# A change to a kernel

A Trainium2 kernel in raw Bass. Each change is traced through the code before it is run; then its result is given, and at the end why.

## The inputs

The reference program's inputs, by name, type and shape:

~~~text
x: float32 [2, 512, 128]
cond_1024: float32 [2, 128]
L0_cond_wi: float32 [128, 128]
L0_cond_ni: float32 [128]
L0_cond_wf: float32 [128, 128]
L0_cond_nf: float32 [128]
L0_cond_wg: float32 [128, 128]
L0_cond_ng: float32 [128]
L0_cond_wo: float32 [128, 128]
L0_cond_no_: float32 [128]
L0_cond_gn: float32 [128]
L0_cond_wm1: float32 [1024, 128]
L0_cond_nm1: float32 [128]
L0_cond_wm2: float32 [128, 512]
L0_cond_nm2: float32 [512]
L0_cond_wa0: float32 [128, 128]
L0_cond_na0: float32 [128]
L0_cond_wa1: float32 [1152, 128]
L0_cond_na1: float32 [128]
L0_cond_wa2: float32 [128, 576]
L0_cond_na2: float32 [576]
L0_cond_wa3: float32 [768, 128]
L0_cond_ba3: float32 [768]
L0_cond_na3: float32 [128]
L0_cond_wr: float32 [768]
L0_cond_wa4: float32 [768, 768]
L0_cond_ba4: float32 [768]
L0_cond_na4: float32 [768]
L1_cond_Wqkv: float32 [128, 384]
L1_cond_Wproj: float32 [128, 128]
L1_cond_bproj: float32 [128]
L1_cond_W1: float32 [128, 512]
L1_cond_b1: float32 [512]
L1_cond_W2: float32 [512, 128]
L1_cond_b2: float32 [128]
L1_cond_g1: float32 [128]
L1_cond_be1: float32 [128]
L1_cond_g2: float32 [128]
L1_cond_be2: float32 [128]
L1_cond_Wada: float32 [128, 768]
L1_cond_bada: float32 [768]
~~~

## The kernel

This version passes the check below. Parts that the changes do not touch are left out, as marked.

~~~python
from contextlib import ExitStack
import numpy as np
import concourse.bass as bass
import concourse.mybir as mybir
FP32 = mybir.dt.float32
BF16 = mybir.dt.bfloat16
ALU = mybir.AluOpType
ACT = mybir.ActivationFunctionType
AX = mybir.AxisListType
P = 128
B = 2
L = 512
D = 128
NT = L // P
H = 16
HD = D // H
MLP = 4 * D
ADA = 576
ADAC = -(-ADA // P)
OUT6 = 6 * D
OC = OUT6 // P
MAGIC = 12582912.0
CLIP = 1e-5
BF16_ONES = 1.0 + 2.0 ** -9 - 2.0 ** -16
BIG = -1e30
def _spans(*items):
    at, out = 0, {}
    for name, width in items:
        out[name] = (at, at + width)
        at += width
    return out, at
CW, CW_N = _spans(("wa0", D), ("wa1", 2 * ADA), ("wa2", ADAC * D), ("wa3", OUT6))
MW, MW_N = _spans(("wi", D), ("wf", D), ("wg", D), ("wo", D), ("wm1", 2 * MLP), ("wm2", MLP))
LW, LW_N = _spans(("Wada", OUT6), ("Wqkv", 3 * D), ("Wproj", D), ("W1", MLP), ("W2", MLP), ("Wqk0", 2 * D))
CR, CR_N = _spans(("c", D), ("na0", D), ("na1", D), ("na2", ADAC * P), ("na3", D), ("sel", 2 * P))
BR, BR_N = _spans(("ni", D), ("nf", D), ("ng", D), ("gn", D), ("no", D), ("nm1", D), ("nm2", MLP),
                  ("ba4", OUT6), ("bproj", D), ("b2", D))
CC, CC_N = _spans(("cT", B), ("g", 2), ("be", 2), ("b1", 4), ("bada", 4),
                  ("ba3", OC), ("wr", OC), ("na4", OC))
R1, R1_N = _spans(("bgate", 2 * D))
KC, KC_N = _spans(("ident", P), ("pickLo", P), ("pickHi", P), ("maskQlo", P), ("maskQhi", P // 2),
                  ("maskKlo", P // 2), ("maskKhi", P), ("count", 16), ("kone", 1))
W4_ROUND = (0, 1, 2, 5)
W4_STEPS = (3, 4)
MAIN = ["wi", "wf", "wg", "wo", "wm1", "wm2"]
WCOL = {n: i for i, n in enumerate(["wa0", "wa1", "wa2", "wa3", "wi", "wf", "wg", "wo", "wm1", "wm2", "wa4"])}
WCOUNT = {"wa0": D * D, "wa1": 2 * ADA * D, "wa2": D * ADA, "wa3": OUT6 * D, "wi": D * D, "wf": D * D,
          "wg": D * D, "wo": D * D, "wm1": 2 * MLP * D, "wm2": D * MLP, "wa4": OUT6 * OUT6}
Q_PART = [0, 0, 0, 1, 2, 1]
K_PART = [1, 2, 0, 0, 0, 1]
SROWS = HD * len(Q_PART)
XROWS = SROWS + 3
ROWS = P // 2
HG = 4
NG = H // HG
HH = H // 2
PICKED = 2
HP = 2 * PICKED
QK_SCALE = (HD ** -0.5, 1.0)
S_ITEMS = [(0, 0, 2), (0, 2, 2), (1, 0, 2), (1, 2, 2)] + [(qt, j, 1) for qt in (2, 3) for j in (0, 2, 1, 3)]
N_GROUPS = B * NG
MAXIMA_AT = 3
def _rotation():
    order = []
    for n in range(N_GROUPS + 1):
        for i in range(len(S_ITEMS)):
            if n < N_GROUPS:
                order.append((n, i))
            if i == MAXIMA_AT and n >= 1:
                order.append((n - 1, "maxima"))
    return order
USES = _rotation()
NUMBER = {what: k for k, what in enumerate(USES)}
SCORES = [sum(i != "maxima" for _, i in USES[:k + 1]) for k in range(len(USES))]
S_BANKS = (4, 5, 7)
ATT_BANKS = (7, 2)
PROJ_BANKS = (4, 3)
XHAT_BANKS = (5, 6)
W1_BANKS = ((7, 4, 5, 0), (2, 3, 0, 2))
W2_BANKS = (1, 4)
E_OLD = {1: 3, 5: 4}
E_NEW = {7: 0, 9: 1, 11: 2}
PV_AT = {6: (0, 1, 3), 10: (2,)}
PV_SLOTS = {0: 2, 1: 4, 3: 4, 2: 5}
SEMAPHORES = [
    "atT_pe", "atT_ready", "at_pe", "attn_ready", "biased", "c_gate", "c_mean", "c_sq", "c_sum", "c_mx", "c_mxb", "s3_pe", "c_mm", "c_q", "c_root", "c_row",
    "c_scale", "c_ssq", "c_tr", "c_xq", "consts_set", "dve_seq", "fT_pe", "fT_ready", "g_ready",
    "gate_pe", "gated", "gelu_ready", "h_ready", "half_ready", "hrow_pe", "inv_ready", "ld_bcast", "ld_col",
    "ld_const", "ld_l1", "ld_mainw", "ld_rows", "ld_x", "ln_bias", "ln_root", "xhat_mid", "ln_var", "low_ready", "m_dq", "m_mean", "m_mm",
    "m_q", "m_q_act", "m_root", "m_ssq", "m_tr", "m_xq", "main_magic", "main_ready", "main_rounded", "masks_ready",
    "minv_ready", "mod_copied", "mod_pe", "mod_ready", "mx_ready", "niT_pe", "ni_ready", "nm_copied", "nm_hi", "nm_left", "nm_mid", "nm_ready", "o_ready",
    "p_ready", "par_ready", "part0", "part1", "part2", "pr_pe", "prod_ready", "pv_pe", "pv_ready", "qk_pe",
    "rest_ready", "picks_init", "picks_ready", "picked_pe", "picked_act", "picked_dve", "s_pe", "s_used", "sg_ready", "sig_ready", "silu_c", "st_pe", "stack_init", "stored", "ug_ready",
    "uhT_pe", "uh_raw", "uh_ready", "uh_ready_act", "v_ones", "v_pe", "v_ready", "w1_pe", "w2_pe", "w4_magic", "w4_ready",
    "w4_rounded", "wm1_pe", "wm2_pe", "wsum_ready", "wtot_pe", "x2_ready", "xh_ready", "xh_ready_dve", "xhatT_pe",
    "xhat_ready", "xmT_ready", "y_ready",
]
def build(nc, x, cond_w, wa4, cond_rows, main_w, l1_w, bcast_rows, cols, rows1, consts, out):
    with ExitStack() as ctx:
        def allocator(stack):
            return lambda name, shape, dt=FP32: stack.enter_context(nc.sbuf_tensor(name, shape, dt))
        ps = ctx.enter_context(nc.psum_tensor("ps", [P, 8 * 512], FP32))
        def bank(i, n=1):
            return ps[:, i * 512:(i + n) * 512]
        sb = allocator(ctx)
        k_f = sb("k_f", [P, KC_N])
        k_b = sb("k_b", [P, KC_N], BF16)
        ones = sb("ones", [P, P])
        unused = sb("unused", [P, 3])
        mhalf = sb("mhalf", [P, 8])
        lw = sb("lw", [P, LW_N])
# ... lines 112 to 129 left out
        QS = [sb(f"QS{b}", [P, HH, L], BF16) for b in range(B)]
        KS = [sb(f"KS{b}", [P, HH, L], BF16) for b in range(B)]
# ... lines 132 to 153 left out
        wsum = mt("wsum", [P, 16])
        wmean = mt("wmean", [P, 16])
        whalf = mt("whalf", [P, 2, 16])
        wraw = mt("wraw", [P, 16])
        winv = mt("winv", [P, 16])
        modraw = mt("modraw", [P, 4 * B])
        gates = mt("gates", [P, 2, B, D])
# ... lines 161 to 164 left out
        cwq = ct("cwq", [P, CW_N], BF16)
        w4 = ct("w4", [P, OC, OUT6])
        w4q = ct("w4q", [P, OC, OUT6], BF16)
        cu = ct("cu", [B, OUT6])
        cq = ct("cq", [B, OUT6])
        cy = ct("cy", [B, OUT6])
        cg = ct("cg", [B, OUT6])
        yc = ct("yc", [P, OC, B])
        gc = ct("gc", [P, OC, B])
        uc = ct("uc", [P, OC, B])
        sqc = ct("sqc", [P, 2, OC, B])
        colv = ct("colv", [P, 12, B])
        cxq = ct("cxq", [P, OC, B], BF16)
        cs = ct("cs", [B, 6, 8])
        dq4 = ct("dq4", [P, B])
# ... lines 180 to 196 left out
        PT = [sb("PT0", [P, 5, 1024])]
# ... lines 198 to 202 left out
        S = {n: ctx.enter_context(nc.semaphore(n)) for n in SEMAPHORES}
        ld_cw = [ctx.enter_context(nc.semaphore(f"ld_cw{i}")) for i in range(4)]
        q_stacked, k_stacked, nm_stacked = ([ctx.enter_context(nc.semaphore(f"{n}_stacked{i}")) for i in range(2)]
                                            for n in ("q", "k", "nm"))
        ld_w4 = [ctx.enter_context(nc.semaphore(f"ld_w4{i}")) for i in range(2)]
        ident = k_f[:, slice(*KC["ident"])]
        ident_b = k_b[:, slice(*KC["ident"])]
        def k_of(name, rows):
            return k_b[rows, slice(*KC[name])]
        def half_rows(j, n=ROWS):
            first = j // 2 * ROWS
            return slice(first, first + n)
        def slot_head(g, j):
            return g * 2 + j % 2
        def tok(t, n=D):
            return slice(t * n, (t + 1) * n)
        def tiles(b):
            return slice(b * NT, (b + 1) * NT)
        def over_tiles(v):
            return v.unsqueeze(1).to_broadcast([P, NT, v.shape[-1]])
        def brow_of(name):
            return brow[:, slice(*BR[name])]
        def crow_of(name, n=None):
            a, z = CR[name]
            return crow[:, a:z if n is None else a + n]
        def par_of(b, i):
            return over_tiles(par[:, b, i * D:(i + 1) * D])
        def cs_of(k, i, j=1):
            return cs[:, k, i:i + j]
        def mean_of(name, p=P):
            return wmean[0:p, WCOL[name]:WCOL[name] + 1]
        def weights(name, c=None):
            a, z = (CW if name in CW else MW)[name]
            n = {"wa2": D, "wm2": D}.get(name, z - a)
            return (cwq if name in CW else mwq)[:, a + (c or 0) * n:a + (c or 0) * n + n]
        COND = [(D, 1, "na0", "wa0", D, 0), (D, 1, "na1", "wa1", 2 * ADA, 1), (ADA, ADAC, "na2", "wa2", D, 0),
                (D, 1, "na3", "wa3", OUT6, 1), (OUT6, OC, "na4", "wa4", OUT6, 0)]
        V3, M_RMS, R_RMS, S_NA, M_NA, R_NA, MX_P, MX, GUARD, STEP, INV, S_RMS = range(12)
        def colv_of(i):
            return colv[:, i, :]
        def over_chunks(v):
            return v.unsqueeze(1).to_broadcast([P, OC, B])
        def ccol_of(name):
            return ccol[:, slice(*CC[name])]
        block = ctx.enter_context(nc.Block())
        def stack_parts(queue, b, i, wanted=range(3)):
            stack, parts, done = ((QS[b], Q_PART, q_stacked[b]), (KS[b], K_PART, k_stacked[b]))[i]
            skip = HP if b == 0 else 0
            for want in wanted:
                queue.wait_ge((S["part0"], S["part1"], S["part2"])[want], 2 * b + i + 1)
                for slot in [s for s, p in enumerate(parts) if p == want]:
                    for half in range(2):
                        first = half * ROWS + slot * HD
                        queue.dma_start(stack[first:first + HD, skip:, :],
                                        part[b][i][want][half * ROWS + skip * HD:(half + 1) * ROWS, :]
                                        ).then_inc(done, 16)
        @block.sync
        def _(sp):
            sp.dma_start(crow[:, :], cond_rows).then_inc(S["ld_rows"], 16)
            for i, name in enumerate(("wa0", "wa1", "wa2", "wa3")):
                sp.dma_start(cw[:, slice(*CW[name])], cond_w[:, slice(*CW[name])]).then_inc(ld_cw[i], 16)
                if i == 0:
                    sp.dma_start(k_f[:, :], consts).then_inc(S["ld_const"], 16)
                    sp.dma_start(ccol[:, :], cols).then_inc(S["ld_col"], 16)
            sp.dma_start(xs[:, :, :], x.rearrange("p (t d) -> p t d", d=D)).then_inc(S["ld_x"], 16)
# ... lines 268 to 293 left out
        def _(pool):
# ... lines 295 to 300 left out
            def root(r, v):
                return nc.gpsimd.tensor_tensor(r, v, mhalf[0:v.shape[0], 0:v.shape[-1]], ALU.pow)
            def low(dst, src, name):
                c = WCOL[name]
                nc.gpsimd.tensor_scalar(dst, src, whalf[:, 1, c:c + 1], None, ALU.is_lt).then_inc(S["low_ready"], 1)
            def c_root(n, k):
                pool.wait_ge(S["c_mean"], n + 1)
                root(cs_of(k, 2), cs_of(k, 1)).then_inc(S["c_root"], 1)
            c_root(0, 0)
            nc.gpsimd.memset(picks[:, :, :, :, :].bitcast(FP32), 0.0).then_inc(S["picks_init"], 1)
            c_root(1, 1)
            pool.wait_ge(S["half_ready"], 2)
            for name in ("wa2", "wa3"):
                a, z = CW[name]
                low(cwq[:, a:z], cw[:, a:z], name)
            c_root(2, 2)
            c_root(3, 3)
            pool.wait_ge(S["half_ready"], 3)
            for c in W4_STEPS:
                low(w4q[:, c, :], w4[:, c, :], "wa4")
# ... lines 321 to 383 left out
            def split_maxima(n):
                nm = negmax[n % 2][:, :, :].rearrange("p t (a h) -> p t a h", a=2)
                left = nmrest[:, :, :].rearrange("p t (a h) -> p t a h", a=2)
                pt = nmpart[n % 2]
                pool.wait_ge(S["s_used"], len(S_ITEMS) * (n + 1))
                nc.gpsimd.tensor_copy(pt[:, :, :, 0, :], nm).then_inc(S["nm_hi"], 1)
                pool.wait_ge(S["nm_hi"], n + 1)
# ... lines 391 to 405 left out
        def _(act):
            def magnitudes(src, name, c=0):
                nc.scalar.activation(junk[:, 0:src.shape[-1]], src, ACT.Abs,
                                     accum_out=wsum[:, WCOL[name] + c:WCOL[name] + c + 1]
                                     ).then_inc(S["wsum_ready"], 1)
            def load_table(fn, i):
                nc.scalar.activation(unused[:, i:i + 1], ones[:, 0:1], fn)
# ... lines 413 to 452 left out
            def round4(c):
                nc.scalar.activation(w4[:, c, :], w4[:, c, :], ACT.Copy, bias=MAGIC, scale=winv[:, 10:11]
                                     ).then_inc(S["w4_magic"], 1)
                act.wait_ge(S["w4_magic"], W4_ROUND.index(c) + 1)
                nc.scalar.activation(w4q[:, c, :], w4[:, c, :], ACT.Copy, bias=-MAGIC).then_inc(S["w4_rounded"], 1)
            act.wait_ge(S["inv_ready"], 1)
            round4(W4_ROUND[0])
            round4(W4_ROUND[1])
# ... lines 461 to 471 left out
            for i, name in enumerate(MAIN):
                a, z = MW[name]
                act.wait_ge(S["inv_ready"], 2 if i < 4 else 3)
                nc.scalar.activation(mw[:, a:z], mw[:, a:z], ACT.Copy, bias=MAGIC, scale=winv[:, WCOL[name]:WCOL[name] + 1]
                                     ).then_inc(S["main_magic"], 1)
# ... lines 477 to 485 left out
            def squares(src, b, stage, width=D, ts=range(NT)):
                ring = 4 if width == D else 2
                for t in ts:
                    old = ssqs[0] - (ring - 1 if width == D or ssqs[0] > 4 * B * NT else 0)
                    if old > 0:
                        act.wait_ge(S["m_ssq"], old)
                    at = ssqs[0] % ring * width
                    nc.scalar.activation(junk[:, at:at + width], src(t), ACT.Square,
                                         accum_out=ssq[b][:, stage, t:t + 1]).then_inc(S["m_ssq"], 1)
                    ssqs[0] += 1
            def to_columns(dst, src, n):
                act.wait_ge(S["m_tr"], n + 1)
                nc.scalar.activation(dst, src, ACT.Copy, bias=-MAGIC).then_inc(S["m_xq"], 1)
# ... lines 499 to 501 left out
            def gate(b, j):
                act.wait_ge(S["m_mm"], 3 * b + j + 1)
                act.wait_ge(S["m_dq"], b + 1)
                for t in range(NT):
                    ins = nc.scalar.activation(fg[b][:, j, t, :], bank(4 * b + (3, 0, 1)[j])[:, tok(t)], ACT.Sigmoid,
                                               scale=dq[b][:, j, t:t + 1])
                ins.then_inc(S["sig_ready"], 1)
# ... lines 509 to 539 left out
            def quantise(b, stage, dst):
                act.wait_ge(S["minv_ready"], B * (stage - 1) + b + 1)
                for t in range(NT // 2, NT):
                    nc.scalar.activation(dst[:, t, :], dst[:, t, :], ACT.Copy, bias=MAGIC,
                                         scale=minv[b][:, 0, t:t + 1]
                                         ).then_inc(S["uh_ready_act" if stage == 4 else "m_q_act"], 1)
            for b in range(B):
                quantise(b, 2, u3[b][:, 0, :, :])
            def centre(b, n, done):
                act.wait_ge(S["ln_bias"], n)
                for t in range(b * NT, b * NT + NT):
                    ins = nc.scalar.activation(xhat[:, t, :], xs[:, t, :], ACT.Identity, bias=nbias[:, t:t + 1],
                                               scale=rstd[:, t:t + 1])
                ins.then_inc(done, 1)
# ... lines 554 to 583 left out
            def modulate_columns(b, i):
                act.wait_ge(S["xhatT_pe"], B * i + b + 1)
                src = bank((1, XHAT_BANKS[b])[i])
                nc.scalar.activation(xmT[b][:, :], src, ACT.Identity, bias=scol[:, i, b:b + 1],
                                     scale=gcol[:, i, b:b + 1]).then_inc(S["xmT_ready"], 1)
            def columns_of_attention(b):
                act.wait_ge(S["atT_pe"], b + 1)
                nc.scalar.activation(xmT[b][:, :], bank(ATT_BANKS[b]), ACT.Copy).then_inc(S["atT_ready"], 1)
# ... lines 592 to 595 left out
            def picked(g, low, i, n, bk):
                act.wait_ge(S["picked_pe"], n)
                if i == 0:
                    ins = nc.scalar.activation(QS[0][:, slot_head(g, low), :], bank(bk), ACT.Copy)
                else:
                    ins = nc.scalar.activation(KS[0][:, slot_head(g, low), :], bank(bk), ACT.Identity,
                                               bias=k_f[:, KC["kone"][0]:KC["kone"][1]])
                ins.then_inc(S["picked_act"], 1)
# ... lines 604 to 624 left out
            def exp_slot(n, s):
                if s == 0 and n >= 2:
                    act.wait_ge(S["pv_pe"], n - 1)
                use = 5 * n + s
                act.wait_ge(S["st_pe"], use + 1)
                nc.scalar.activation(PT[n % 2][:, s, :], bank(2 * (use % 2), 2), ACT.Exp
                                     ).then_inc(S["p_ready"], 1)
            def copy_values(n):
                act.wait_ge(S["pv_pe"], n + 1)
                if n >= 2:
                    act.wait_ge(S["at_pe"], n - 1)
                nc.scalar.activation(pvs[n % 2][:, :], bank(6), ACT.Copy).then_inc(S["pv_ready"], 1)
            def copy_maxima(n):
                k = NUMBER[n, "maxima"]
                act.wait_ge(S["s_pe"], k + 1)
                if n >= 2:
                    act.wait_ge(nm_stacked[n % 2], 32 * (n // 2))
                nc.scalar.activation(nmT[n % 2][:, :], bank(S_BANKS[k % 3])[0:3 * HG, 0:L // 2].bitcast(BF16), ACT.Copy
                                     ).then_inc(S["nm_copied"], 1)
# ... lines 644 to 662 left out
            def gelu(b):
                for c in range(MLP // P):
                    act.wait_ge(S["w1_pe"], 4 * b + c + 1)
                    nc.scalar.activation(hid[b][:, c * L:(c + 1) * L], bank(W1_BANKS[b][c]), ACT.Gelu,
                                         bias=ccol[:, CC["b1"][0] + c:CC["b1"][0] + c + 1]
                                         ).then_inc(S["gelu_ready"], 1)
# ... lines 669 to 672 left out
        def _(dve):
            seq = [0]
            def then(ins):
                seq[0] += 1
                ins.then_inc(S["dve_seq"], 1)
                dve.wait_ge(S["dve_seq"], seq[0])
            def later(ins):
                seq[0] += 1
                ins.then_inc(S["dve_seq"], 1)
            def settle():
                dve.wait_ge(S["dve_seq"], seq[0])
            V = nc.vector
            def means(first, n, total, i):
                cols = slice(first, first + n)
                a = KC["count"][0]
                dve.wait_ge(S["wtot_pe"], total)
                if first == 10:
                    then(V.tensor_reduce(wraw[:, cols], bank(7)[:, 10:10 + OC], AX.X, ALU.add))
                src = wraw if first == 10 else bank(7)
                then(V.tensor_tensor(wraw[:, cols], src[:, cols], k_f[:, a + first:a + first + n], ALU.mult))
                V.tensor_scalar(wmean[:, cols], wraw[:, cols], CLIP, None, ALU.max)
                V.tensor_scalar(whalf[:, 0, cols], wraw[:, cols], CLIP, 0.5, ALU.max, ALU.mult)
                V.tensor_scalar(whalf[:, 1, cols], wraw[:, cols], CLIP, -0.5, ALU.max, ALU.mult
                                ).then_inc(S["half_ready"], 1)
                dve.wait_ge(S["half_ready"], i)
            def high(dst, src, name, lows):
                c = WCOL[name]
                if lows:
                    dve.wait_ge(S["low_ready"], lows)
                then(V.scalar_tensor_tensor(dst, src, whalf[:, 0, c:c + 1], dst, ALU.is_gt, ALU.subtract))
            def ternary(dst, src, name):
                c = WCOL[name]
                then(V.tensor_scalar(dst, src, whalf[:, 1, c:c + 1], None, ALU.is_lt))
                high(dst, src, name, 0)
            def clip4(c):
                dve.wait_ge(S["w4_rounded"], W4_ROUND.index(c) + 1)
                then(V.tensor_scalar(w4q[:, c, :], w4q[:, c, :], -1.0, 1.0, ALU.max, ALU.min))
            def high4(c):
                high(w4q[:, c, :], w4[:, c, :], "wa4", 2 + W4_STEPS.index(c) + 1)
            def ln_stats(ts, eps):
                for t in ts:
                    V.bn_stats(bnst[:, t, :], xs[:, t, :]).then_inc(S["dve_seq"], 1)
                    seq[0] += 1
                dve.wait_ge(S["dve_seq"], seq[0])
                for t in ts:
                    V.bn_aggr(bnmv[:, t, :], bnst[:, t, :]).then_inc(S["dve_seq"], 1)
                    seq[0] += 1
                dve.wait_ge(S["dve_seq"], seq[0])
                V.tensor_scalar(veps[:, ts[0]:ts[-1] + 1], bnmv[:, ts[0]:ts[-1] + 1, 1], eps, None, ALU.add
                                ).then_inc(S["ln_var"], 1)
            def ln_apply(ts, n, done=None):
                dve.wait_ge(S["ln_root"], n)
                for t in ts:
                    ins = V.tensor_scalar(xhat[:, t, :], xs[:, t, :], bnmv[:, t, 0:1], rstd[:, t:t + 1],
                                          ALU.subtract, ALU.mult)
                    if done is not None and t == ts[-1]:
                        ins.then_inc(done, 1)
                    elif t == ts[-1]:
                        then(ins)
            def ln_bias(b, n):
                dve.wait_ge(S["ln_root"], n)
                V.scalar_tensor_tensor(nbias[:, tiles(b)], bnmv[:, tiles(b), 0], -1.0, rstd[:, tiles(b)],
                                       ALU.mult, ALU.mult).then_inc(S["ln_bias"], 1)
            def c_mean(k, n, i, eps):
                dve.wait_ge(S["c_ssq"], i)
                V.tensor_scalar(cs_of(k, 1), cs_of(k, 0), 1.0 / n, eps, ALU.mult, ALU.add).then_inc(S["c_mean"], 1)
            def c_quantise(k, i):
                n, chunks, _, w, _, _ = COND[k]
                then(V.tensor_reduce(cs_of(k, 3), cu[:, 0:n], AX.X, ALU.max, apply_absolute_value=True))
                dve.wait_ge(S["c_root"], i)
                then(V.scalar_tensor_tensor(cs_of(k, 4), cs_of(k, 1), CLIP / 127, cs_of(k, 2), ALU.mult, ALU.mult))
                then(V.scalar_tensor_tensor(cs_of(k, 5), cs_of(k, 3), 1.0 / 127, cs_of(k, 4), ALU.mult, ALU.max))
                then(V.reciprocal(cs_of(k, 6), cs_of(k, 5)))
                V.tensor_scalar(cq[:, 0:chunks * P], cu[:, 0:chunks * P], cs_of(k, 6), MAGIC, ALU.mult, ALU.add
                                ).then_inc(S["c_q"], 1)
            def row_done(ins, i):
                ins.then_inc(S["c_row"], 1)
                dve.wait_ge(S["c_row"], i)
            def c_scale(k):
                n, chunks, _, w, _, _ = COND[k]
                V.scalar_tensor_tensor(cs_of(k, 7), cs_of(k, 5), mean_of(w, B), cs_of(k, 2), ALU.mult, ALU.mult
                                       ).then_inc(S["c_scale"], 1)
            def c_columns(k):
                chunks = COND[k][1]
                dve.wait_ge(S["c_tr"], k + 1)
                V.tensor_scalar(cxq[:, 0:chunks, :].rearrange("p c b -> p (c b)"), bank(6)[:, 0:chunks * B],
                                MAGIC, None, ALU.subtract).then_inc(S["c_xq"], 1)
            dve.wait_ge(S["silu_c"], 1)
            dve.wait_ge(S["consts_set"], 3)
# ... lines 762 to 764 left out
            dve.wait_ge(S["ld_const"], 16)
            V.tensor_copy(k_b[:, :], k_f[:, :]).then_inc(S["masks_ready"], 1)
            means(0, 2, 1, 1)
            ternary(weights("wa0"), cw[:, slice(*CW["wa0"])], "wa0")
            c_scale(0)
# ... lines 770 to 772 left out
            dve.wait_ge(S["c_scale"], 1)
            row_done(V.tensor_scalar(cy[:, 0:D], bank(0)[0:B, 0:D], cs_of(0, 7), None, ALU.mult), 1)
            then(V.tensor_tensor(cu[:, 0:D], cy[:, 0:D], crow_of("na1"), ALU.mult))
            c_mean(1, D, 2, 1e-8)
            c_quantise(1, 2)
            c_scale(1)
            c_columns(1)
            means(2, 2, 2, 2)
            dve.wait_ge(S["ld_x"], 16)
            ln_stats(list(range(NT)), 1e-6)
# ... lines 783 to 790 left out
            c_quantise(2, 3)
            c_scale(2)
            c_columns(2)
            high(weights("wa3"), cw[:, slice(*CW["wa3"])], "wa3", 2)
            means(10, 1, 3, 3)
            V.reciprocal(winv[:, 10:11], wmean[:, 10:11]).then_inc(S["inv_ready"], 1)
            dve.wait_ge(S["c_mm"], 3)
            dve.wait_ge(S["c_scale"], 3)
            row_done(V.tensor_scalar(cy[:, 0:D], bank(0)[0:B, 0:D], cs_of(2, 7), None, ALU.mult), 3)
            then(V.tensor_tensor(cu[:, 0:D], cy[:, 0:D], crow_of("na3"), ALU.mult))
            c_mean(3, D, 4, 1e-8)
            c_quantise(3, 4)
            c_scale(3)
            c_columns(3)
            def column_mean(i, total, mean, eps):
                dve.wait_ge(S["c_sum"], i + 1)
                then(V.tensor_reduce(colv_of(total), bank(6)[:, 32 + 16 * i:32 + 16 * i + OC * B]
                                     .rearrange("p (c b) -> p b c", b=B), AX.X, ALU.add))
                V.tensor_scalar(colv_of(mean), colv_of(total), 1.0 / OUT6, eps, ALU.mult, ALU.add
                                ).then_inc(S["c_mean"], 1)
            dve.wait_ge(S["s3_pe"], 1)
            then(V.tensor_copy(colv_of(V3), bank(0)[:, 256:256 + B]))
            dve.wait_ge(S["c_mm"], 4)
            for b in range(B):
                ins = V.scalar_tensor_tensor(yc[:, :, b], bank(1)[:, 0:OC * B].rearrange("p (c b) -> p c b", b=B)[:, :, b],
                                             colv[:, V3, b:b + 1], ccol_of("ba3"), ALU.mult, ALU.add)
            then(ins)
            V.tensor_tensor(sqc[:, 0, :, :], yc[:, :, :], yc[:, :, :], ALU.mult).then_inc(S["c_sq"], 1)
            clip4(0)
            clip4(1)
            column_mean(0, S_RMS, M_RMS, 1e-6)
            high4(3)
            dve.wait_ge(S["c_root"], 5)
            then(V.tensor_tensor(gc[:, :, :], yc[:, :, :], over_chunks(colv_of(R_RMS)), ALU.mult))
            then(V.tensor_tensor(gc[:, :, :], gc[:, :, :], ccol_of("wr").unsqueeze(2).to_broadcast([P, OC, B]), ALU.mult))
            V.tensor_tensor(sqc[:, 1, :, :], gc[:, :, :], gc[:, :, :], ALU.mult).then_inc(S["c_sq"], 1)
            then(V.tensor_tensor(uc[:, :, :], gc[:, :, :], ccol_of("na4").unsqueeze(2).to_broadcast([P, OC, B]), ALU.mult))
            V.tensor_reduce(colv_of(MX_P), uc[:, :, :].rearrange("p c b -> p b c"), AX.X, ALU.max,
                            apply_absolute_value=True).then_inc(S["c_mx"], 1)
            column_mean(1, S_NA, M_NA, 1e-8)
            dve.wait_ge(S["c_mxb"], 1)
            later(V.tensor_reduce(colv_of(MX), bank(5)[:, 0:B * P].rearrange("p (b n) -> p b n", b=B), AX.X, ALU.max))
            means(4, 4, 4, 4)
            V.reciprocal(winv[:, 4:8], wmean[:, 4:8]).then_inc(S["inv_ready"], 1)
            dve.wait_ge(S["c_root"], 6)
            settle()
            then(V.scalar_tensor_tensor(colv_of(GUARD), colv_of(M_NA), CLIP / 127, colv_of(R_NA), ALU.mult, ALU.mult))
            then(V.scalar_tensor_tensor(colv_of(STEP), colv_of(MX), 1.0 / 127, colv_of(GUARD), ALU.mult, ALU.max))
            then(V.reciprocal(colv_of(INV), colv_of(STEP)))
            then(V.tensor_tensor(uc[:, :, :], uc[:, :, :], over_chunks(colv_of(INV)), ALU.mult))
            then(V.tensor_scalar(uc[:, :, :], uc[:, :, :], MAGIC, None, ALU.add))
            V.tensor_scalar(cxq[:, :, :], uc[:, :, :], MAGIC, None, ALU.subtract).then_inc(S["c_xq"], 1)
            high4(4)
            clip4(2)
            clip4(5)
            V.tensor_scalar(unused[:, 2:3], k_f[:, 0:1], 0.0, None, ALU.mult).then_inc(S["w4_ready"], 1)
            then(V.scalar_tensor_tensor(dq4[:, :], colv_of(STEP), mean_of("wa4"), colv_of(R_NA), ALU.mult, ALU.mult))
            means(8, 2, 5, 5)
            V.reciprocal(winv[:, 8:10], wmean[:, 8:10]).then_inc(S["inv_ready"], 1)
            ln_stats(list(range(NT, B * NT)), 1e-6)
            ln_apply(list(range(NT)), 1)
            dve.wait_ge(S["ld_bcast"], 16)
            def parameters(b):
                dve.wait_ge(S["c_mm"], 5 + b)
                V.scalar_tensor_tensor(par[:, b, :], bank(2 * b, 2)[:, 0:OUT6], dq4[:, b:b + 1], brow_of("ba4"),
                                       ALU.mult, ALU.add).then_inc(S["par_ready"], 1)
                dve.wait_ge(S["par_ready"], b + 1)
            def modulate(b, i):
                then(V.scalar_tensor_tensor(mx[b][:, :, :], par_of(b, i + 1), 1.0, xhat[:, tiles(b), :],
                                            ALU.add, ALU.mult))
                V.tensor_tensor(mx[b][:, :, :], mx[b][:, :, :], par_of(b, i), ALU.add).then_inc(S["mx_ready"], 1)
            def m_mean(b, stage, width=D, eps=1e-8):
                dve.wait_ge(S["m_ssq"], (B * stage + b + 1) * NT if width == D else B * NT * (stage + 1) - (B - 1 - b))
                V.tensor_scalar(vms[b][:, stage, :], ssq[b][:, stage, :], 1.0 / width, eps, ALU.mult, ALU.add
                                ).then_inc(S["m_mean"], 1)
            def m_steps(b, stage):
                n = 3 if stage == 0 else 1
                dve.wait_ge(S["m_root"], B * stage + b + 1)
                then(V.scalar_tensor_tensor(guard[b][:, :], vms[b][:, stage, :], CLIP / 127, rms[b][:, stage, :],
                                            ALU.mult, ALU.mult))
                then(V.scalar_tensor_tensor(stepq[b][:, 0:n, :], amax[b][:, 0:n, :], 1.0 / 127,
                                            guard[b][:, :].unsqueeze(1).to_broadcast([P, n, NT]),
                                            ALU.mult, ALU.max))
                ins = V.reciprocal(minv[b][:, 0:n, :], stepq[b][:, 0:n, :])
                n = B * (0, 0, 1, 2, 3)[stage] + b + 1
                ins.then_inc(S["minv_ready"], 1)
                dve.wait_ge(S["minv_ready"], n)
            def m_scales(b, stage, names):
                for j, name in enumerate(names):
                    ins = V.scalar_tensor_tensor(dq[b][:, j, :], stepq[b][:, j, :], mean_of(name), rms[b][:, stage, :],
                                                 ALU.mult, ALU.mult)
                ins.then_inc(S["m_dq"], 1)
                return ins
            def m_quantise(b, j, ts=range(NT)):
                for t in ts:
                    ins = V.tensor_scalar(u3[b][:, j, t, :], u3[b][:, j, t, :], minv[b][:, j, t:t + 1], MAGIC,
                                          ALU.mult, ALU.add)
                ins.then_inc(S["m_q"], 1)
# ... lines 889 to 893 left out
            def main_clip(first, end):
                cols = slice(MW[MAIN[first]][0], MW[MAIN[end - 1]][1])
                dve.wait_ge(S["main_rounded"], end)
                V.tensor_scalar(mwq[:, cols], mwq[:, cols], -1.0, 1.0, ALU.max, ALU.min).then_inc(S["main_ready"], 1)
            main_clip(0, 4)
            for b in range(B):
# ... lines 900 to 904 left out
                dve.wait_ge(S["ug_ready"], b + 1)
                then(V.tensor_reduce(amax[b][:, :, :], u3[b][:, :, :, :], AX.X, ALU.max, apply_absolute_value=True))
                m_steps(b, 0)
                m_quantise(b, 0)
# ... lines 909 to 920 left out
            def silu(b, j):
                for t in range(NT):
                    ins = V.scalar_tensor_tensor(fg[b][:, j, t, :], bank(4 * b + (3, 0, 1)[j])[:, tok(t)],
                                                 dq[b][:, j, t:t + 1], fg[b][:, j, t, :], ALU.mult, ALU.mult)
                then(ins)
# ... lines 926 to 951 left out
            for b in range(B):
                m_mean(b, 2)
                if b == 0:
                    dve.wait_ge(S["ug_ready"], B + 1)
                later(V.tensor_reduce(amax[b][:, 0, :], u3[b][:, 0, :, :], AX.X, ALU.max, apply_absolute_value=True))
            settle()
            for b in range(B):
                m_steps(b, 2)
                m_quantise(b, 0, range(NT // 2))
                m_scales(b, 2, ["wo"])
            def residual(b, src, i, done=None):
                then_n = [V.scalar_tensor_tensor(mx[b][:, t, :], src[:, tok(t)], dq[b][:, 0, t:t + 1],
                                                 par[:, b, i * D:(i + 1) * D], ALU.mult, ALU.mult)
                          for t in range(NT)]
                then(then_n[-1])
                ins = V.tensor_tensor(xs[:, tiles(b), :], xs[:, tiles(b), :], mx[b][:, :, :], ALU.add)
                if done is not None:
                    seq_wait(ins, done, b + 1)
                else:
                    then(ins)
            def seq_wait(ins, done, value):
                ins.then_inc(done, 1)
                dve.wait_ge(done, value)
# ... lines 975 to 988 left out
            for b in range(B):
                m_mean(b, 3)
                if b == 0:
                    dve.wait_ge(S["ug_ready"], B + 2)
                later(V.tensor_reduce(amax[b][:, 0, :], u3[b][:, 0, :, :], AX.X, ALU.max, apply_absolute_value=True))
            settle()
            for b in range(B):
# ... lines 996 to 1022 left out
            def gated_copies(b):
                dve.wait_ge(S["uhT_pe"], b + 1)
                for c in range(MLP // P // 2, MLP // P):
                    V.tensor_scalar(xh[b][:, c, :], bank(4 * b + c), -MAGIC, None, ALU.add
                                    ).then_inc(S["xh_ready_dve"], 1)
            gated_copies(0)
# ... lines 1029 to 1037 left out
            def split_rest(b):
                for i in range(2):
                    dve.wait_ge(S["part0"], 2 * b + i + 1)
                    V.scalar_tensor_tensor(rest[b][i][:, :], bank(2 + i), QK_SCALE[i], part[b][i][0][:, :],
                                           ALU.mult, ALU.subtract).then_inc(S["rest_ready"], 1)
            def split_last(b):
                for i in range(2):
                    dve.wait_ge(S["part1"], 2 * b + i + 1)
                    V.tensor_tensor(part[b][i][2][:, :], rest[b][i][:, :], part[b][i][1][:, :], ALU.subtract
                                    ).then_inc(S["part2"], 1)
# ... lines 1048 to 1050 left out
            for low in range(2):
                dve.wait_ge(S["picked_pe"], 2 * low + 2)
                V.tensor_scalar(KS[0][:, slot_head(0, low), :], bank(5 + 2 * low),
                                k_f[:, KC["kone"][0]:KC["kone"][1]], None, ALU.add).then_inc(S["picked_dve"], 1)
            def row_maxima(n, i):
                qt, h0, nh = S_ITEMS[i]
                k = NUMBER[n, i]
                w = (qt + 1) * P
                if n >= 2 and i == 0:
                    dve.wait_ge(S["nm_ready"], n - 1)
                dve.wait_ge(S["s_pe"], k + 1)
                V.tensor_reduce(negmax[n % 2][:, qt, h0:h0 + nh],
                                bank(S_BANKS[k % 3])[:, 0:nh * w].rearrange("p (h w) -> p h w", w=w),
                                AX.X, ALU.max, negate=True).then_inc(S["s_used"], 1)
            def divide(n):
                b, g = divmod(n, NG)
                dve.wait_ge(S["at_pe"], n + 1)
                src = bank(6).rearrange("p (n w) -> p n w", w=32)
                then(V.reciprocal(rden[n % 2][:, :, :], src[:, :, HD:HD + 1]))
                V.tensor_tensor(attn[b][:, :, g * HG * HD:(g + 1) * HG * HD].rearrange("p t (h d) -> p t h d", d=HD),
                                src[:, :, 0:HD].rearrange("p (t h) d -> p t h d", h=HG),
                                rden[n % 2][:, :, :].rearrange("p (t h) d -> p t h d", h=HG)
                                .to_broadcast([P, NT, HG, HD]), ALU.mult).then_inc(S["attn_ready"], 1)
            def add_attention(b):
                dve.wait_ge(S["pr_pe"], b + 1)
                dve.wait_ge(S["biased"], b + 1)
                then(V.tensor_tensor(xs[:, tiles(b), :], xs[:, tiles(b), :],
                                     bank(PROJ_BANKS[b]).rearrange("p (t d) -> p t d", d=D), ALU.add))
                ln_stats(list(range(b * NT, b * NT + NT)), 1e-5)
            for n in range(N_GROUPS + 3):
                for i in range(len(S_ITEMS)):
                    if n < N_GROUPS:
                        row_maxima(n, i)
# ... lines 1084 to 1103 left out
        def _(pe):
            T = nc.tensor
            def totals(first, n, sums):
                pe.wait_ge(S["wsum_ready"], sums)
                T.matmul(bank(7)[:, first:first + n], ones[:, :], wsum[:, first:first + n], start=True, stop=True
                         ).then_inc(S["wtot_pe"], 1)
            def c_transpose(k):
                pe.wait_ge(S["c_q"], k + 1)
                for c in range(COND[k][1]):
                    ins = T.transpose(bank(6)[:, c * B:(c + 1) * B], cq[:, tok(c)], ident[0:B, 0:B])
                ins.then_inc(S["c_tr"], 1)
            def c_product(k):
                n, chunks, _, w, n_out, bk = COND[k]
                pe.wait_ge(S["c_xq"], k + 1)
                for a in range(0, n_out, 512):
                    z = min(a + 512, n_out)
                    for c in range(chunks):
                        ins = T.matmul(bank(bk + a // 512)[0:B, 0:z - a], cxq[:, c, :], weights(w, c)[:, a:z],
                                       start=(c == 0), stop=(c == chunks - 1))
                ins.then_inc(S["c_mm"], 1)
# ... lines 1124 to 1127 left out
            c_product(0)
            totals(2, 2, 4)
            c_transpose(1)
            c_product(1)
            c_transpose(2)
            c_product(2)
            totals(10, OC, 10)
            pe.wait_ge(S["ld_l1"], 32)
            pe.wait_ge(S["silu_c"], 2)
            a = LW["Wada"][0]
            for i, j in enumerate((0, 1, 3, 4)):
                ins = T.matmul(bank(4)[:, 16 + B * i:16 + B * (i + 1)], lw[:, a + j * D:a + (j + 1) * D], scT[:, :],
                               start=True, stop=True)
            ins.then_inc(S["mod_pe"], 1)
            c_transpose(3)
            pe.wait_ge(S["c_scale"], 4)
            a = CR["sel"][0]
            for b in range(B):
                ins = T.matmul(bank(0)[:, 256 + b:256 + b + 1], crow[:, a + b * P:a + (b + 1) * P], cs_of(3, 7),
                               start=True, stop=True)
            ins.then_inc(S["s3_pe"], 1)
            pe.wait_ge(S["c_xq"], 4)
            for c in range(OC):
                ins = T.matmul(bank(1)[:, c * B:(c + 1) * B], weights("wa3")[:, tok(c)], cxq[:, 0, :],
                               start=True, stop=True)
            ins.then_inc(S["c_mm"], 1)
            def column_sum(i):
                pe.wait_ge(S["c_sq"], i + 1)
                T.matmul(bank(6)[:, 32 + 16 * i:32 + 16 * i + OC * B], ones[:, :],
                         sqc[:, i, :, :].rearrange("p c b -> p (c b)"), start=True, stop=True).then_inc(S["c_sum"], 1)
            column_sum(0)
            totals(4, 4, 14)
            column_sum(1)
            pe.wait_ge(S["c_mx"], 1)
            for b in range(B):
                ins = T.matmul(bank(5)[:, tok(b)], colv[:, MX_P, b:b + 1].to_broadcast([P, P]),
                               ident, start=True, stop=True)
            ins.then_inc(S["c_mxb"], 1)
            pe.wait_ge(S["c_xq"], 5)
            pe.wait_ge(S["w4_ready"], 1)
            for b in range(B):
                if b:
                    totals(8, 2, 16)
                for a in range(0, OUT6, 512):
                    z = min(a + 512, OUT6)
                    for c in range(OC):
                        ins = T.matmul(bank(2 * b + a // 512)[:, 0:z - a], cxq[:, c, b:b + 1].to_broadcast([P, P]),
                                       w4q[:, c, a:z], start=(c == 0), stop=(c == OC - 1))
                ins.then_inc(S["c_mm"], 1)
            a = LW["Wada"][0]
            g0 = R1["bgate"][0]
            for i, j in enumerate((2, 5)):
                for b in range(B):
                    dst = bank(5)[:, (2 * i + b) * D:(2 * i + b + 1) * D]
                    T.matmul(dst, scT[:, b:b + 1].to_broadcast([P, P]), lw[:, a + j * D:a + (j + 1) * D],
                             start=True, stop=False)
                    ins = T.matmul(dst, ones[0:1, :], row1[:, g0 + i * D:g0 + (i + 1) * D], start=False, stop=True)
            ins.then_inc(S["gate_pe"], 1)
            def to_columns(dst, src, done):
                for t in range(NT):
                    ins = T.transpose(dst[:, tok(t)], src(t), ident)
                ins.then_inc(done, 1)
            def rows_product(b, dst, j, name, done):
                for t in range(NT):
                    ins = T.matmul(dst[:, tok(t)], xq3[b][:, j, tok(t)], weights(name), start=True, stop=True)
                ins.then_inc(done, 1)
            pe.wait_ge(S["mod_copied"], 2)
            pe.wait_ge(S["main_ready"], 1)
            for b in range(B):
                for j in range(3):
                    if j < 2:
                        pe.wait_ge(S["m_q"], 2 * b + j + 1)
                    else:
                        pe.wait_ge(S["m_q_act"], NT * (b + 1))
                    to_columns(bank(4 * b + j), lambda t: u3[b][:, j, t, :], S["m_tr"])
                for j, name in enumerate(("wi", "wf", "wg")):
                    pe.wait_ge(S["m_xq"], 3 * b + j + 1)
                    rows_product(b, bank(4 * b + (3, 0, 1)[j]), j, name, S["m_mm"])
                pe.wait_ge(S["sig_ready"], 3 * b + 1)
                to_columns(bank(4 * b + 2), lambda t: fg[b][:, 1, t, :], S["fT_pe"])
            for b in range(B):
                pe.wait_ge(S["ni_ready"], b + 1)
                to_columns(bank(4 * b + 3), lambda t: orow[b][:, t, :], S["niT_pe"])
            for b in range(B):
                pe.wait_ge(S["h_ready"], b + 1)
                to_columns(bank(4 * b), lambda t: hT[b][:, tok(t)], S["hrow_pe"])
            for b in range(B):
# ... lines 1215 to 1235 left out
            def gated_columns(b, ts):
                half = NT // 2
                for t in ts:
                    if t < half:
                        pe.wait_ge(S["uh_ready"], half * b + t + 1)
                    else:
                        pe.wait_ge(S["uh_ready_act"], half * b + t - half + 1)
                    for c in range(MLP // P):
                        ins = T.transpose(bank(4 * b + c)[:, tok(t)], uh[b][:, t, tok(c)], ident)
                if ts[-1] == NT - 1:
                    ins.then_inc(S["uhT_pe"], 1)
            def second_product(b):
                pe.wait_ge(S["xh_ready"], 2 * (b + 1))
                pe.wait_ge(S["xh_ready_dve"], 2 * (b + 1))
                for t in range(NT):
                    for c in range(MLP // P):
                        ins = T.matmul(bank(4 * b)[:, tok(t)], xh[b][:, c, tok(t)], weights("wm2", c),
                                       start=(c == 0), stop=(c == MLP // P - 1))
                ins.then_inc(S["wm2_pe"], 1)
# ... lines 1255 to 1259 left out
            def pick(g, low, i, p, bk):
                pe.wait_ge((S["part0"], S["part1"], S["part2"])[p], i + 1)
                return T.matmul(bank(bk), picks[:, i, p, slot_head(g, low), :], part[0][i][p][:, :],
                                start=(p == 0), stop=(p == 2))
# ... lines 1264 to 1293 left out
            def bank_free(k):
                if k >= 3 and USES[k - 3][1] == "maxima":
                    pe.wait_ge(S["nm_copied"], USES[k - 3][0] + 1)
                elif k >= 3:
                    pe.wait_ge(S["s_used"], SCORES[k - 3])
            def score_item(n, i):
# ... lines 1300 to 1307 left out
                elif i == 0:
                    pe.wait_ge(q_stacked[b], 32 * len(Q_PART))
                    pe.wait_ge(k_stacked[b], 32 * len(K_PART))
                for j in range(nh):
                    h = slot_head(g, h0 + j)
# ... lines 1313 to 1318 left out
            def maxima(n):
                k = NUMBER[n, "maxima"]
                bank_free(k)
                pe.wait_ge(S["nm_ready"], n + 1)
                dst = bank(S_BANKS[k % 3])[0:3 * HG, 0:L // 2].bitcast(BF16)
                for t in range(NT):
                    ins = T.transpose(dst[:, tok(t)], nmpart[n % 2][:, t, :, :, :].rearrange("p a c h -> p (a c h)"), ident_b)
                ins.then_inc(S["s_pe"], 1)
            def p_at(j, kt):
                half, low = divmod(j, 2)
                if kt == 2:
                    return 4, half * L + low * 2 * P
                return low if kt == 0 else 2 + low, half * L + (3 * P if kt == 3 else 0)
# ... lines 1332 to 1369 left out
            def values_rows(n):
                pe.wait_ge(S["pv_ready"], n + 1)
                to_columns(bank(6), lambda t: pvs[n % 2][:, tok(t)], S["at_pe"])
            def columns_of_attention(b):
                pe.wait_ge(S["attn_ready"], NG * (b + 1))
                to_columns(bank(ATT_BANKS[b]), lambda t: attn[b][:, t, :], S["atT_pe"])
            def projection(b):
                pe.wait_ge(S["gated"], 4 * B)
                pe.wait_ge(S["atT_ready"], b + 1)
                for t in range(NT):
                    ins = T.matmul(bank(PROJ_BANKS[b])[:, tok(t)], xmT[b][:, tok(t)], wproj_g[:, b, :],
                                   start=True, stop=True)
                ins.then_inc(S["pr_pe"], 1)
            def norm_columns(b):
                pe.wait_ge(S["xhat_ready"], B + b + 1)
                to_columns(bank(XHAT_BANKS[b]), lambda t: xhat[:, b * NT + t, :], S["xhatT_pe"])
            def up(b, cs):
                pe.wait_ge(S["xmT_ready"], B + b + 1)
                a = LW["W1"][0]
                for c in cs:
                    T.matmul(bank(W1_BANKS[b][c]), lw[:, a + c * P:a + (c + 1) * P], xmT[b][:, :],
                             start=True, stop=True).then_inc(S["w1_pe"], 1)
            def down(b, t, c, dst):
                pe.wait_ge(S["gelu_ready"], 4 * b + c + 1)
                return T.matmul(dst, hid[b][:, c * L + t * P:c * L + (t + 1) * P], w2_g[:, b, c * D:(c + 1) * D],
                                start=(c == 0), stop=(c == MLP // P - 1))
# ... lines 1396 to 1440 left out
def kernel(**inputs):
# ... lines 1442 to 1447 left out
    def chunks(w):
        return w.reshape(-1, P, w.shape[1]).transpose(1, 0, 2).reshape(P, -1)
    def pad(v, n):
        return _np.concatenate([v, _np.zeros((n - v.shape[0],) + v.shape[1:], v.dtype)])
    def rows2(v):
        return _np.broadcast_to(v, (B, v.shape[-1]))
# ... lines 1454 to 1488 left out
    for name, v in packed.items():
        v = _np.ascontiguousarray(v)
        arrays[f"in_{name}"] = v
        args.append(nc.dram_tensor(f"in_{name}", v.shape, _mybir.dt.from_np(v.dtype), kind="ExternalInput").ap())
    args.append(nc.dram_tensor("out_rows", (P, B * NT * D), FP32, kind="ExternalOutput").ap())
# ... lines 1494 to 1498 left out
~~~

## The check

Each version is built for the chip and then run in the instruction-level simulator with its race detector on. The run must end, and the outputs must be finite and agree with the reference within bounds. A version can fail by a data race, a semaphore race, a deadlock, NaN or inf, wrong values, a read of memory that it has not written, or a refusal by the build. The simulator fills memory that was never written with NaN and refuses most reads of bytes that still belong to an earlier tile. The race detector takes semaphore waits and drains, with what follows from them, as order. Queue order serves between TensorE's matmuls and transposes, except in the row-tile case below; on another engine it does not order a compute instruction's write after an earlier compute instruction's read, whatever the distance. It also counts as data races, when nothing orders them, two engines on one PSUM bank and 32-partition quadrant, reads included; two matmuls from different row tiles of one tiling mode into one bank and quadrant; and two Pool instructions in which different Q7 cores both read or both write the same 16 partitions, the cores being counted from each operand's start partition. A wait on an engine's compute instruction covers its earlier compute instructions. Most reads of SBUF or PSUM bytes last written under another tensor's name are refused, padding included.

## Change 1, to the kernel above

~~~diff
--- before.py
+++ after.py
@@ -42,6 +42,7 @@
                   ("maskKlo", P // 2), ("maskKhi", P), ("count", 16), ("kone", 1))
 W4_ROUND = (0, 1, 2, 5)
 W4_STEPS = (3, 4)
+W4_ORDER = (0, 1, 3, 4, 2, 5)
 MAIN = ["wi", "wf", "wg", "wo", "wm1", "wm2"]
 WCOL = {n: i for i, n in enumerate(["wa0", "wa1", "wa2", "wa3", "wi", "wf", "wg", "wo", "wm1", "wm2", "wa4"])}
 WCOUNT = {"wa0": D * D, "wa1": 2 * ADA * D, "wa2": D * ADA, "wa3": OUT6 * D, "wi": D * D, "wf": D * D,
@@ -827,11 +828,11 @@
             then(V.tensor_tensor(uc[:, :, :], gc[:, :, :], ccol_of("na4").unsqueeze(2).to_broadcast([P, OC, B]), ALU.mult))
             V.tensor_reduce(colv_of(MX_P), uc[:, :, :].rearrange("p c b -> p b c"), AX.X, ALU.max,
                             apply_absolute_value=True).then_inc(S["c_mx"], 1)
+            clip4(2)
             column_mean(1, S_NA, M_NA, 1e-8)
             dve.wait_ge(S["c_mxb"], 1)
             later(V.tensor_reduce(colv_of(MX), bank(5)[:, 0:B * P].rearrange("p (b n) -> p b n", b=B), AX.X, ALU.max))
-            means(4, 4, 4, 4)
-            V.reciprocal(winv[:, 4:8], wmean[:, 4:8]).then_inc(S["inv_ready"], 1)
+            high4(4)
             dve.wait_ge(S["c_root"], 6)
             settle()
             then(V.scalar_tensor_tensor(colv_of(GUARD), colv_of(M_NA), CLIP / 127, colv_of(R_NA), ALU.mult, ALU.mult))
@@ -840,10 +841,11 @@
             then(V.tensor_tensor(uc[:, :, :], uc[:, :, :], over_chunks(colv_of(INV)), ALU.mult))
             then(V.tensor_scalar(uc[:, :, :], uc[:, :, :], MAGIC, None, ALU.add))
             V.tensor_scalar(cxq[:, :, :], uc[:, :, :], MAGIC, None, ALU.subtract).then_inc(S["c_xq"], 1)
-            high4(4)
-            clip4(2)
-            clip4(5)
-            V.tensor_scalar(unused[:, 2:3], k_f[:, 0:1], 0.0, None, ALU.mult).then_inc(S["w4_ready"], 1)
+            dve.wait_ge(S["w4_rounded"], len(W4_ROUND))
+            V.tensor_scalar(w4q[:, W4_ROUND[3], :], w4q[:, W4_ROUND[3], :], -1.0, 1.0, ALU.max, ALU.min
+                            ).then_inc(S["w4_ready"], 1)
+            means(4, 4, 4, 4)
+            V.reciprocal(winv[:, 4:8], wmean[:, 4:8]).then_inc(S["inv_ready"], 1)
             then(V.scalar_tensor_tensor(dq4[:, :], colv_of(STEP), mean_of("wa4"), colv_of(R_NA), ALU.mult, ALU.mult))
             means(8, 2, 5, 5)
             V.reciprocal(winv[:, 8:10], wmean[:, 8:10]).then_inc(S["inv_ready"], 1)
@@ -1164,15 +1166,17 @@
                                ident, start=True, stop=True)
             ins.then_inc(S["c_mxb"], 1)
             pe.wait_ge(S["c_xq"], 5)
-            pe.wait_ge(S["w4_ready"], 1)
             for b in range(B):
                 if b:
+                    pe.wait_ge(S["half_ready"], 4)
                     totals(8, 2, 16)
                 for a in range(0, OUT6, 512):
                     z = min(a + 512, OUT6)
-                    for c in range(OC):
+                    for c in W4_ORDER:
+                        if c == W4_ROUND[3]:
+                            pe.wait_ge(S["w4_ready"], 1)
                         ins = T.matmul(bank(2 * b + a // 512)[:, 0:z - a], cxq[:, c, b:b + 1].to_broadcast([P, P]),
-                                       w4q[:, c, a:z], start=(c == 0), stop=(c == OC - 1))
+                                       w4q[:, c, a:z], start=(c == W4_ORDER[0]), stop=(c == W4_ORDER[-1]))
                 ins.then_inc(S["c_mm"], 1)
             a = LW["Wada"][0]
             g0 = R1["bgate"][0]
~~~

### Trace

1. Hunks in order.
 - Constant `W4_ORDER = (0, 1, 3, 4, 2, 5)`.
 - DVE: `clip4(2)` moves up, before `column_mean(1, ...)`. It touches `w4q[:,2,:]` and `w4_rounded`.
 - DVE: `means(4,4,4,4)` and the `winv[:,4:8]` reciprocal leave this spot and `high4(4)` takes it (`w4q[:,4,:]`, `low_ready`).
 - DVE, after the fifth `c_xq`: `high4(4)`, `clip4(2)`, `clip4(5)` and the `unused[:,2:3]` marker go. An inline clip of chunk 5 carries `w4_ready`. Then come `means(4,...)` (bank 7, `half_ready`) and the reciprocal (`inv_ready`).
 - PE: the `w4_ready` wait moves inside the chunk loop, at c == 5. A wait `half_ready >= 4` precedes `totals(8,2,16)`. Chunk order and start/stop flags follow `W4_ORDER`.

2. Chunk loop by hand. For b=0, a=0, z=512, bank 0, c runs 0, 1, 3, 4, 2, 5: start at c=0, stop at c=5, and a wait at c=5 because `W4_ROUND[3]` is 5. For a=512, z=768, bank 1, the order repeats with 256 columns. For b=1 the banks are 2 and 3. Each of the six chunks occurs once. One group closes before the next opens, and the groups lie in different banks. The first matmul clears the bits and the rest add, which the Trainium skill (PSUM) gives as the accumulation rule. Reordering alters only the order of the sum; the operands are rounded activations and ternary weights, so the partial sums are integers well inside fp32.

3. Can PE read chunks 0, 1, 3, 4 or 2 too early? It now holds only `pe.wait_ge(S["c_xq"], 5)`. Increments of `c_xq`: `c_columns(0..3)` give 4, and the `cxq` subtract gives 5. On DVE before that subtract stand `clip4(0)`, `clip4(1)`, `high4(3)`, `clip4(2)` and `high4(4)`, each wrapped in `then`, which waits for its own completion. So all five chunks are final when `c_xq` reaches 5.

4. Chunk 5. DVE runs `dve.wait_ge(S["w4_rounded"], len(W4_ROUND))`, i.e. 4, the value old `clip4(5)` used (index 3 + 1). The in-place clip increments `w4_ready` itself, so the signal fires at its completion. PE waits before its first c=5 matmul; the three later waits at c=5 pass at once. The ordering is engine-attached, as the Trainium skill (PSUM) requires.

5. `clip4(2)` earlier: it waits `w4_rounded >= 3`. ACT's `round4` waits only on its own `w4_magic` and, before the first one, on `inv_ready` 1, which DVE raises after `means(10,...)`, well before this point. The calls for chunks 2 and 5 are in omitted ACT lines.

6. Does `high4(4)` find its input? It waits `low_ready >= 2+1+1 = 4`. Pool gives 1 and 2 for wa2 and wa3, then 3 and 4 in the `W4_STEPS` loop, after `c_root(3, 3)` and `half_ready` 3. Both `half_ready` 3 and the `c_mean` values those roots need come earlier on DVE. Nothing printed in that loop waits for `c_mean` 6 or `c_xq` 5, so no new cycle forms there. ACT rewrites `w4` only for chunks 0, 1, 2 and 5, so `w4[:,4,:]` is untouched.

7. The removed wait on `means(4)`. Formerly `w4_ready` came after `means(4)`, so it also kept `totals(8,2,16)` from writing bank 7 while DVE read bank 7. Is that protection lost? PE now waits `half_ready >= 4` first. Increments: `means(0)` 1, `means(2)` 2, `means(10)` 3, `means(4)` 4, `means(8)` 5. In `means(4)` the only bank 7 read is the `then`-wrapped multiply into `wraw`, complete before the `half_ready` producer is issued. No bank 7 collision remains. All increments are DVE's, each followed by DVE's own `half_ready` wait, so value 4 has a single meaning.

8. Cycle test between DVE and PE. `means(4)` waits `wtot_pe` 4: totals(0), (2), (10), (4) give it, the last issued before `column_sum(1)`. PE in b=0 needs `c_xq` 5 and `w4_ready` 1, both before `means(4)` on DVE. PE in b=1 needs `half_ready` 4, raised without any b=0 result. `means(8,...)` needs `wtot_pe` 5, issued after that wait. The chain is acyclic.

9. Cycle test with ACT. `inv_ready` 2 now follows the chunk 5 clip, so it needs `w4_rounded` 4. ACT's MAIN loop waits `inv_ready` 2 at i=0. If `round4` for chunk 5 stood after that wait, ACT and DVE would block each other. Eleven ACT lines between the second `round4` and the loop are left out, as are the lines after 476, so the position cannot be read. Printed lines show no such inversion. Two calls following the first two before the loop is the natural layout, but this stays a residual risk.

10. Other waits carried by the old marker. Writes to banks 0 to 3: the DVE reads of bank 0 (`V3`) and bank 1 (`yc`) precede `c_xq` 5, as do the wa1 results in banks 1 to 3. Bank 5 is rewritten by the gate matmuls; its reader, the `later` MX reduce, is waited by `high4(4)`'s `then` and by `settle()`. DVE working on bank 7 in `means(4)` beside PE on banks 0 and 1 touches different banks. `unused[:,2:3]` has no reader in the printed code.

11. DVE neighbours. `clip4(2)` sits between the MX_P reduce and `column_mean`, sharing no bytes with either. The `winv[:,4:8]` reciprocal reads `wmean[:,4:8]` after the `half_ready` 4 wait, which covers the earlier write. `dq4` reads `wmean` column 10, which `means(4)` does not write; STEP was completed through `then`. `cxq` is not rewritten by the added work. New operands are SBUF bf16 clips of a form already used, so legality holds.

12. Weighing. No fault follows from the printed lines. The riskiest new access is `totals(8,2,16)` into bank 7, closed by `pe.wait_ge(S["half_ready"], 4)`. Early reads of `w4q` are closed by the `then` waits ahead of the fifth `c_xq`. The one doubt is the unseen place of ACT's chunk 5 rounding, which would show as a deadlock. The forecast is a pass.

Verdict before the run: it passes the check (chance of passing: 86 in 100).

### Result

The version passed the check. It also gave the right result on a Trainium2 chip.

## Why change 1 passed

A near version failed with a data race:

~~~text
PsumBankConflict: PSUM bank conflict (core 0): PE WRITE(ps) and the earlier DVE READ(ps) both use PSUM bank 7, partitions 0-31, and nothing orders them: the earlier instruction is DVE instruction #96 and engine PE is only synchronized with DVE instructions through #95.
Prior Instruction I-1075 : DVE TensorTensor wait:S[wtot_pe]>=4 out=[dt.float32@wraw_set+4:[[16, 128], [1, 4]]] in=[dt.float32@ps_set+3588:[[4096, 128], [1, 4]], dt.float32@k_f_set+772:[[785, 128], [1, 4]]] op=AluOpType.mult  update:S[dve_seq]++1
[cut]
~~~

From that version to this one:

~~~diff
--- before.py
+++ after.py
@@ -1169,4 +1169,5 @@
             for b in range(B):
                 if b:
+                    pe.wait_ge(S["half_ready"], 4)
                     totals(8, 2, 16)
                 for a in range(0, OUT6, 512):
~~~

The place most likely to break is bank 7. `totals(8, 2, 16)` writes bank 7 columns 8 to 9, while `means(4, 4, 4, 4)` on DVE reads columns 4 to 7 of the same bank.

In the kernel before the change, `w4_ready` was raised after `means(4, ...)`. PE's one wait on it therefore also covered that read. The change raises `w4_ready` on the chunk 5 clip and puts `means(4, ...)` after it, so that wait no longer covers the read. `pe.wait_ge(S["half_ready"], 4)` replaces it: the bank 7 multiply is wrapped in `then`, so it is complete before the producer of `half_ready` 4 is issued.

The near version lacks only this line. Its message names the DVE TensorTensor with `wait:S[wtot_pe]>=4`, reading `ps` from element 3588 = 7 * 512 + 4, and a PE write to bank 7. PE is ordered only through DVE #95, likely the clip that carries `w4_ready`; the read is #96. The write is likely `totals(8, 2, 16)`, as the message does not print its operands.

The columns are disjoint, but the check and the Trainium skill's PSUM page count a conflict by bank and 32-partition quadrant.

The trace in hindsight. The forecast was right. Step 7 decided it: it asked whether moving `w4_ready` lost the cover over bank 7, and closed the question with the `half_ready` wait that the near version lacks. Recounted, `half_ready` 4 is `means(4)`, and chunk 5 is met four times, so three later waits pass at once. Steps 5 and 9 met the left-out ACT lines, which hold the chunk 2 and 5 rounding; step 9 guessed the natural layout. The result settles that doubt: no deadlock arose in the simulator, and the chip run ended with the right result.

To carry over. When a signal is raised earlier and work is moved behind it, list every PSUM read that the old wait also covered, by bank and quadrant rather than by column. Check that the other engine's next access to that bank and quadrant, reads included, is still ordered after the read, by a wait of its own or by an earlier wait that covers it.
